# A change to a kernel

A Trainium2 kernel in raw Bass for eight cores. Each change is traced through the code before it is run; then its result is given, and at the end why.

## The inputs

From the reference program:

~~~python
kernel_name = 'mk_macaron_d2_jaxref_r4_1ac6cd'
~~~

The reference program's inputs, by name, type and shape, before any split over the cores:

~~~text
L0_attn_x: float32 [2, 2048, 256]
L0_attn_norm1_w: float32 [256]
L0_attn_norm2_w: float32 [256]
L0_attn_in_proj_w: float32 [1280, 256]
L0_attn_out_proj_w: float32 [256, 256]
L0_attn_fc_w: float32 [1024, 256]
L0_attn_proj_w: float32 [256, 1024]
L0_ffn_gamma: float32 [256]
L0_ffn_beta: float32 [256]
L0_ffn_w_q: float32 [2048, 256]
L0_ffn_keys: float32 [8, 64, 2, 128]
L0_ffn_key_in: float32 [4096, 256]
L0_ffn_key_out: float32 [4096, 256]
L1_attn_wq: float32 [16, 256, 16]
L1_attn_bq: float32 [16, 1, 16]
L1_attn_wk: float32 [16, 256, 16]
L1_attn_bk: float32 [16, 1, 16]
L1_attn_wv: float32 [16, 256, 16]
L1_attn_bv: float32 [16, 1, 16]
L1_attn_wo: float32 [256, 256]
L1_attn_bo: float32 [256]
L1_ffn_gate_W: float32 [256, 8]
L1_ffn_gate_b: float32 [8]
L1_ffn_expert_W: float32 [8, 256, 256]
L1_ffn_expert_b: float32 [8, 256]
~~~

## The kernel

This version passes the check below. Parts that the changes do not touch are left out, as marked.

~~~python
from contextlib import ExitStack
import numpy as np
import concourse.bass as bass
from concourse import mybir
F32 = mybir.dt.float32
F16 = mybir.dt.float16
BF16 = mybir.dt.bfloat16
U32 = mybir.dt.uint32
U16 = mybir.dt.uint16
ALU = mybir.AluOpType
ACT = mybir.ActivationFunctionType
AX_X = mybir.AxisListType.X
P = 128
D = 256
DH = D // P
LN_EPS = 1e-5
def wait_count(eng, sem, count):
    if count > 0:
        eng.wait_ge(sem, count)
# ... lines 20 to 53 left out
def row_statistics(c, st, NT, mean, rstd, var_eps=None, x=None, x_in=None):
    Q = NT // 4
    w = [c.sb(f"rows_w{i}", [P, NT]) for i in range(4)]
# ... lines 57 to 61 left out
    def statistics(dve):
        for t in range(NT if x_in is not None else 0):
# ... lines 64 to 67 left out
        m0, v0, m1, v1 = (st[:, 0:NT, k] for k in (1, 2, 4, 5))
# ... lines 69 to 97 left out
def peer_ffn(nc, name, x, st, ident, ident16, NALL, NT, w, yT_dram, keys_dram, x_in=None):
    gamma, beta, w_q, keysT, key_inT, key_out = w
    H, K, NK, KD = 8, 8, 64, 128
    NE = NK * NK
    NJ = NE // P
    JG = 4
    NG = NJ // JG
    HK = H * K
    S = 2 * H * NK
    HM = P // 4
    NB = 4
    MQ = P // 2 // NB
    WS = 4096.0
    KS = 64.0
# ... lines 112 to 118 stand in the diff
        keyout = c.sb("keyout", [P, 2, NJ * D], F16)
# ... lines 120 to 126 stand in the diff
            sp.dma_start(yTp[:, u % RT].rearrange("p q h n -> p (q h n)"), yT_dram[u, :, :]).then_inc(y_in[u % RT], 16)
        keys_there, keys_kept = c.sem("keys_there"), c.sem("keys_kept")
        PIECES = NALL // 2
        PIECE = NJ * D // PIECES
        assert DH * NE == NJ * D
        def piece_of(buf, part, i):
            return buf[:, part, i * PIECE:(i + 1) * PIECE]
        KEYS = tuple((buf, which, part) for which, buf in enumerate((keyin, keyout)) for part in range(2))
        with Chip(nc, name + "a") as a:
# ... lines 136 to 139 left out
            RY = 4
# ... lines 141 to 166 left out
            KEPT = NT // 2
# ... lines 168 to 185 left out
            with nc.Block() as block:
                @block.sync
                def _(sp):
                    load_rows(sp)
                    loads(sp)
                    for i in range(PAIRS):
# ... lines 192 to 197 left out
                        if i == LEAD // 2 + RY - 1:
                            for u in range(LEAD):
# ... lines 200 to 222 left out
                def _(dve):
                    statistics(dve)
                    def y_pair(i, k):
                        wait_count(dve, transposed, i - RY + 1)
                        for a in range(2):
                            t = 2 * i + a
                            ins = dve.tensor_scalar(y[:, i % RY, a, :], tile_of(x, t), mean[:, one(t)], rstd[:, one(t)],
                                                    ALU.subtract, ALU.mult)
                        ins.then_inc(y_ready, 1)
                    def stats_pair(i, k):
                        dve.wait_ge(yT_ready, i + 1)
                        for h in range(DH):
                            st = bst[:, h, i, :]
                            ins = dve.bn_stats(st, yT[:, i % RY, h, :, :].rearrange("p a n -> p (a n)"))
                        ins.then_inc(stats_done, 1)
# ... lines 238 to 307 left out
                def _(act):
                    root(act)
                    def yT_pair(i, k):
# ... lines 311 to 314 left out
                        if i < KEPT:
                            act.activation(yTh[:, i % RY, 0].rearrange("p h a n -> p (h a n)"), psT[:, i % RY, :], ACT.Copy)
                        act.activation(yT[:, i % RY].rearrange("p h a n -> p (h a n)"), psT[:, i % RY, :], ACT.Copy
                                       ).then_inc(yT_ready, 1)
                        if SPLIT_KEYS:
                            act.wait_ge(keys_in[i % RAW], 16 * (i // RAW + 1))
                            act.activation(piece_of(keyin, 0, i), raw[:, i % RAW, :], ACT.Copy, scale=KS
# ... lines 322 to 324 left out
                    for n, pairs in enumerate(FOLDS):
                        pairs_of(act, FOLDS[n - 1] if n else 2, pairs, yT_pair)
                        act.wait_ge(folded, n + 1)
                        act.activation(wc[:, n // 2, (n % 2) * 512:(n % 2 + 1) * 512], psW[:, n % 2, :],
                                       ACT.Copy).then_inc(fold_copied, 1)
# ... lines 330 to 333 left out
                    for h in range(DH):
                        act.activation(wcp[:, 0, h, :], wc[:, h, :], ACT.Identity, scale=xscale[:, h:h + 1]
                                       ).then_inc(scaled_high, 1)
                    for n in range(2):
                        act.wait_ge(shift_done, n + 1)
                        act.activation(shift_high[:, n * 512:(n + 1) * 512], psW[:, n, :], ACT.Copy, scale=KS)
                        act.activation(shift_wide[:, n * 512:(n + 1) * 512], psW[:, n, :], ACT.Copy, scale=KS
                                       ).then_inc(shift_copied, 1)
        with Chip(nc, name + "b") as b:
# ... lines 343 to 359 left out
            NC = 4
            RUN = 4
            cat = b.sb("cat", [P, NC, 2, HK], F16)
            catT = b.sb("catT", [P, 2, NC, P // 2, RUN], F16)
            iota8 = b.sb("iota8", [P, K, 2 * HK], U16)
            iota128 = b.sb("iota128", [P, P], F16)
            spot = b.sb("spot", [P, HM, NJ], F16)
            left = b.sb("left", [P, 2, HM, P], F16)
            right = b.sb("right", [P, 2, 2, HM, NJ], F16)
            A = b.sb("A", [P, 2, NJ, P])
# ... lines 370 to 374 left out
            psA = b.ps("psA", [P, 2, 512])
# ... lines 376 to 378 left out
            sims_done, sim_copied, sim_used = (
                b.sem(n) for n in ("sims_done", "sim_copied", "sim_used"))
            expo_ready, ex_ready, cat_ready, cat_turned, catT_ready = (
                b.sem(n) for n in ("expo_ready", "ex_ready", "cat_ready", "cat_turned", "catT_ready"))
            factors_ready, built, A_ready = b.sem("factors_ready"), b.sem("built"), b.sem("A_ready")
            o_done, gelu_done, prod_ready, prod_used, x_added = (
                b.sem(n) for n in ("o_done", "gelu_done", "prod_ready", "prod_used", "x_added"))
            high_ready, rest_ready, parts_ready = b.sem("high_ready"), b.sem("rest_ready"), b.sem("parts_ready")
            vec_parts_ready = b.sem("vec_parts_ready")
            neg_ready, topf_ready = b.sem("neg_ready"), b.sem("topf_ready")
# ... lines 389 to 396 stand in the diff
                return range(first, first + SPLITS.get((t, g), 0) if SPLIT_KEYS else first)
            def run(eng, step):
                for t in range(-LEAD, NT):
                    step(t, t // 2)
            def has(t):
# ... lines 402 to 408 stand in the diff
                    eng.wait_ge(vec_parts_ready, len(VEC_LOWS) * t + VEC_LOWS.index(g) + 1)
                else:
                    eng.wait_ge(parts_ready, len(LOWS) * t + LOWS.index(g) + 1)
            def before(t, g, back):
                return divmod(NG * t + g - back, NG)
            with nc.Block() as block:
                @block.gpsimd
                def _(pool):
# ... lines 417 to 419 left out
                    def step(t, i, k=None):
                        for g in range(NG):
# ... lines 422 to 427 left out
                def _(sp):
                    def load_out_keys(i):
                        wait_count(sp, out_low, i - RING + 1)
                        src = key_out.rearrange("(c j) d -> c (j d)", j=NJ)
                        sp.dma_start(G[:, i % RING, :], src[:, i * PIECE:(i + 1) * PIECE]).then_inc(out_in[i % RING], 16)
                    def step(t, i, k=None):
                        k = t % 2 if k is None else k
                        u = t + LEAD
                        if has(u) and u >= LEAD:
                            wait_count(sp, o_done, NG * (u - RT + 1))
                            load_y(sp, u)
                        if SPLIT_KEYS and t == -LEAD:
# ... lines 440 to 450 left out
                def _(pe):
                    PASSES = ((0, 0), (0, 1), (1, 0))
                    def experts(t, g, k, i):
                        if g == 0:
                            pe.wait_ge(y_in[t % RT], 16 * (t // RT + 1))
# ... lines 456 to 459 left out
                        for j in range(JG):
                            for h in range(DH):
                                at = h * NE + (g * JG + j) * P
                                for n, (kp, yp) in enumerate(PASSES):
                                    mm = pe.matmul(bank(t, g)[:, j * P:(j + 1) * P], keyin[:, kp, at:at + P],
                                                   yTp[:, t % RT, yp, h, :], start=(j == 0 and h == 0 and n == 0),
                                                   stop=(g in VEC_LOWS and n == 2), skip_group_check=True)
                        mm.then_inc(o_done, 1)
                    def subtract(t, g):
                        if t == 0 and g == 0:
                            pe.wait_ge(neg_ready, 1)
                        pe.wait_ge(high_ready, NG * t + g + 1)
                        pe.matmul(bank(t, g), neg_ident[:], GP[:, g % RING, 0, :], start=False, stop=True,
                                  skip_group_check=True).then_inc(rest_ready, 1)
                    def combine(t, g, k):
# ... lines 475 to 479 left out
                        for j in range(JG):
                            jj = g * JG + j
                            for n, (gp, kp) in enumerate(PASSES):
                                mm = pe.matmul(psX[:, k, 0:D], GP[:, g % RING, gp, j * P:(j + 1) * P],
                                               keyout[:, kp, jj * D:(jj + 1) * D],
                                               start=(jj == 0 and n == 0), stop=(jj == NJ - 1 and n == 2))
                        mm.then_inc(prod_used, 1)
                    def build(u, q):
                        h = q // (NB // 2)
                        pe.wait_ge(factors_ready, 2 * u + h + 1)
                        wait_count(pe, A_ready, NB * u + q)
                        for n in range(MQ):
                            m = (q * MQ + n) % HM
                            for part in range(2):
                                for s in range(2):
                                    rows = slice(64 * s, 64 * s + 64)
                                    mm = pe.matmul(psA[:, s, n * NJ:(n + 1) * NJ], left[rows, h, m, :],
                                                   right[rows, h, part, m, :], start=(part == 0), stop=(part == 1))
                        mm.then_inc(built, 1)
# ... lines 499 to 505 stand in the diff
                                pe.matmul(psS[:], yTp[:, u % RT, yp, h, :], wcp[:, wp, h, cols],
                                          start=(h == 0 and n == 0), stop=False)
                        pe.matmul(psS[:], shift_rows[:], shift[:, cols], start=False, stop=True).then_inc(sims_done, 1)
# ... lines 509 to 515 stand in the diff
                        mm.then_inc(cat_turned, 1)
                    def step(t, i, k=None):
                        k = t % 2 if k is None else k
# ... lines 519 to 536 stand in the diff
                        combine(NT - 1, g, 1)
                @block.scalar
                def _(act):
                    def split_high(t, g):
                        for i in splits(t, g):
                            act.wait_ge(out_in[i % RING], 16 * (i // RING + 1))
                            act.activation(piece_of(keyout, 0, i), G[:, i % RING, :], ACT.Copy, scale=KS)
                            act.activation(G[:, i % RING, :], G[:, i % RING, :], ACT.Copy, scale=KS).then_inc(out_high, 1)
                    def high(t, g):
                        act.wait_ge(prod_ready, NG * t + g + 1)
                        wait_count(act, prod_used, NG * t + g - RING + 1)
                        act.activation(GP[:, g % RING, 0, :], bank(t, g), ACT.Copy).then_inc(high_ready, 1)
# ... lines 549 to 554 stand in the diff
                        for g in range(NG):
                            split_high(t, g)
                            if has(before(t, g, 2)[0]) and before(t, g, 2)[1] in LOWS:
                                low(*before(t, g, 2))
                            if t == 0 and g == 0 and SPLIT_KEYS:
                                act.wait_ge(out_low, PIECES)
                            if has(t):
                                act.wait_ge(o_done, NG * t + g + 1)
                                wait_count(act, prod_ready, NG * t + g - RING + 1)
                                act.activation(G[:, g % RING, :], bank(t, g), ACT.Gelu, scale=1 / KS
# ... lines 565 to 597 stand in the diff
                    run(act, step)
                    high(NT - 1, NG - 1)
                    low(NT - 1, NG - 2)
                    low(NT - 1, NG - 1)
                @block.vector
                def _(dve):
                    flat = lambda ap: ap.rearrange("p h k -> p (h k)")
                    def product(t, g, k):
                        dve.wait_ge(gelu_done, NG * t + g + 1)
                        if g == 0:
                            dve.wait_ge(A_ready, NB * t + NB)
                        dve.tensor_tensor(bank(t, g), G[:, g % RING, :],
                                          A[:, k, g * JG:(g + 1) * JG, :].rearrange("p j n -> p (j n)"),
                                          ALU.mult).then_inc(prod_ready, 1)
                    def factors(u, h, stage, k):
                        ms = slice(h * HM, (h + 1) * HM)
                        def cells(ap):
                            return ap.rearrange("p m (c r) -> p m c r", r=RUN)
                        def count(width):
                            return (iota128[:, 0:width].rearrange("p (c r) -> p c r", r=RUN).unsqueeze(1)
                                    .broadcast_to([P, HM, width // RUN, RUN]))
                        def row(n, width):
                            return catT[:, k, n, ms, :].unsqueeze(2).broadcast_to([P, HM, width // RUN, RUN])
                        if stage == 0:
                            dve.wait_ge(catT_ready, u + 1)
                            wait_count(dve, built, NB * (u - 1) + (NB // 2) * (h + 1))
                            dve.tensor_tensor(cells(left[:, h]), count(P), row(0, P), ALU.is_equal)
                        elif stage == 1:
                            dve.tensor_tensor(cells(spot[:]), count(NJ), row(1, NJ), ALU.is_equal)
                        elif stage == 2:
                            dve.drain()
                            dve.tensor_tensor(cells(right[:, h, 1]), cells(spot[:]), row(3, NJ), ALU.mult)
# ... lines 630 to 671 stand in the diff
                            dve.drain()
                            dve.tensor_tensor(ixy[:].rearrange("p a n -> p (a n)"), hot[:, 0], hot[:, 1], ALU.add)
                            dve.drain()
                            dve.tensor_scalar(upper[:], ixy[:, 1, :], float(NJ), None, ALU.is_ge)
                        else:
                            twice = lambda ap: ap.unsqueeze(1).broadcast_to([P, 2, HK])
                            dve.wait_ge(ex_ready, u + 1)
# ... lines 679 to 682 left out
                            dve.scalar_tensor_tensor(out=cat[:, 0, :, :], in0=twice(ixy[:, 1, :]), scalar=float(NJ),
                                                     in1=twice(ixy[:, 0, :]), op0=ALU.is_ge, op1=ALU.add)
                            dve.scalar_tensor_tensor(out=cat[:, 1, :, :], in0=twice(upper[:]), scalar=-float(NJ),
                                                     in1=twice(ixy[:, 1, :]), op0=ALU.mult, op1=ALU.add)
                            dve.drain()
                            weighted = lambda out: dve.scalar_tensor_tensor(
                                out=out, in0=ex[:], scalar=WS, in1=inv[:].unsqueeze(1).broadcast_to([P, K, H]),
# ... lines 690 to 696 left out
                    def low(t, g):
                        dve.wait_ge(high_ready, NG * t + g + 1)
                        dve.tensor_tensor(GP[:, g % RING, 1, :], bank(t, g), GP[:, g % RING, 0, :], ALU.subtract
                                          ).then_inc(vec_parts_ready, 1)
                    def add_x(t, k):
                        dve.wait_ge(prod_used, NG * t + NG)
                        xt = tile_of(x, t)
                        dve.scalar_tensor_tensor(out=xt, in0=psX[:, k, 0:D], scalar=0.5 / (PS * KS), in1=xt,
                                                 op0=ALU.mult, op1=ALU.add).then_inc(x_added, 1)
                    def row_stats(t):
                        dve.bn_stats(st[:, t, :], x[:, t, :])
                    def step(t, i, k=None):
                        k = t % 2 if k is None else k
# ... lines 710 to 733 stand in the diff
                    add_x(NT - 1, 1)
                    dve.drain()
                    row_stats(NT - 1)
def moe_ffn(nc, name, x, st, ident, NT, w, tokens=None, x_stored=None, own=None):
    gate_w, gate_b, expert_w, expert_b = w
    E, KTOP = 8, 2
    SCORE_EPS, W_MIN = 1e-4, 0.1
    KS = 512.0
    PASSES = ((0, 0), (0, 1), (1, 0))
    GT = 4
    NGR = NT // GT
    DUOS = 2 * E // 2
    with Chip(nc, name) as c:
        mean, rstd = c.sb("mean", [P, NT]), c.sb("rstd", [P, NT])
# ... lines 748 to 786 left out
        def has(n):
            return 0 <= n < NGR
# ... lines 789 to 807 left out
        _, statistics, root = row_statistics(c, st, NT, mean, rstd)
        with nc.Block() as block:
# ... lines 810 to 894 left out
            def _(act):
                root(act)
                def copy_tiles(n, half, k):
                    act.wait_ge(turned, turns_before(n) + half + 1)
                    tiles = slice(2 * half, 2 * half + 2)
                    act.activation(yT[:, k, tiles, :, :].rearrange("p a h n -> p (a h n)"), psT[:], ACT.Copy)
                    act.activation(yTp[:, k, 0, tiles, :, :].rearrange("p a h n -> p (a h n)"), psT[:], ACT.Copy
                                   ).then_inc(turn_copied, 1)
                def copy_comb(n):
                    act.wait_ge(turned, turns_of_comb(n) + 1)
                    wait_count(act, bias_done, 2 * n)
                    act.activation(combT[:].rearrange("e a n -> e (a n)"), psT[0:E, :], ACT.Copy
                                   ).then_inc(turn_copied, 1)
                def step(n, k):
# ... lines 909 to 911 left out
                    if n == -1:
                        for h, half in WPIECES:
                            act.wait_ge(ew_in[2 * half + h], 16)
                            act.activation(ewp[:, 0, h, cols_of(half)], ew[:, h, cols_of(half)], ACT.Copy, scale=KS
# ... lines 916 to 923 left out
            def _(dve):
                statistics(dve)
                def normalise(n):
                    wait_count(dve, turned, turns_before(n - 1) + 2 if n > 0 else 0)
                    for a in range(GT):
                        t = GT * n + a
                        ins = dve.tensor_scalar(y[:, a, :], tile_of(x, t), mean[:, one(t)], rstd[:, one(t)],
                                                ALU.subtract, ALU.mult)
                    ins.then_inc(y_ready, 1)
# ... lines 933 to 943 left out
                def route_weights(n, k, piece):
# ... lines 945 to 952 left out
                    elif piece == 1:
# ... lines 954 to 974 left out
                def combine(n, u, k):
                    ep, tp = u % (E // 2), u // (E // 2)
                    for q in range(2):
# ... lines 978 to 981 left out
                        for a in range(2):
                            ta = 2 * tp + a
                            xt = tile_of(x, GT * n + ta)
                            ins = dve.scalar_tensor_tensor(out=xt, in0=psY[:, u % 2, a, q * D:(q + 1) * D],
                                                           scalar=comb[:, k, ta, e:e + 1], in1=xt,
                                                           op0=ALU.mult, op1=ALU.add)
                    ins.then_inc(duo_used, 1)
# ... lines 989 to 995 left out
                def step(n, k):
# ... lines 997 to 1005 left out
                    for u in range(DUOS):
# ... lines 1007 to 1010 left out
                        if u == 2 and has(n - 1):
                            row_stats(n - 1)
# ... lines 1013 to 1044 left out
                def row_stats(n):
                    for t in range(GT * n, GT * (n + 1) if tokens is None else GT * n):
                        dve.bn_stats(st[:, t, :], x[:, t, :])
                run(dve, step)
                row_stats(NGR - 1)
                own_part(NGR - 1)
def recurrent_block(nc, name, x, st, ident, NT, SEQ, w):
    norm1, norm2, in_projT, out_projT, fcT, projT = w
    HD = 16
# ... lines 1054 to 1056 left out
    NS = NT // GT
# ... lines 1058 to 1060 left out
    KS = 512.0
# ... lines 1062 to 1064 left out
    with Chip(nc, name) as c:
        mean, rstd, var_eps = c.sb("mean", [P, NT]), c.sb("rstd", [P, NT]), c.sb("var_eps", [P, NT])
# ... lines 1067 to 1088 left out
        FIVE = (five, odd[:].rearrange("p (f h n) -> p f h n", f=PARTS, h=DH))
# ... lines 1090 to 1099 left out
        PR = 3
# ... lines 1101 to 1146 left out
        with nc.Block() as block:
# ... lines 1148 to 1271 left out
            def _(act):
# ... lines 1273 to 1276 left out
                def copy_turned(dst, parts, base, half):
                    cols = slice(2 * half * P, 2 * (half + 1) * P)
                    src = psT[:].rearrange("p (h n) -> p h n", h=DH)
                    act.wait_ge(turned, base + half + 1)
                    act.activation(dst[:, :, cols], src, ACT.Copy)
                    act.activation(parts[:, 0, :, cols], src, ACT.Copy).then_inc(turn_copied, 1)
                def mean_square(n):
# ... lines 1284 to 1289 left out
                    act.activation(root2[:], ms[:], ACT.Sqrt, bias=r_eps[:], scale=1.0 / D).then_inc(root2_ready, 1)
                def hid_parts_high(n, m):
                    act.wait_ge(emptied, fc_base(n) + m + 1)
                    act.activation(hidp[:, 0, m, :], hid[:, m, :], ACT.Copy).then_inc(hid_high, 1)
# ... lines 1294 to 1298 left out
                def in_weights_high(hh):
                    act.wait_ge(w_scaled, hh + 1)
                    act.activation(wip[:, 0, hh, :], wi[:, hh, :], ACT.Copy, scale=KS).then_inc(w_high, 1)
                def step(n, k):
# ... lines 1303 to 1306 left out
                    if runs(n + 1):
                        wait_count(act, mixed_ready, n)
                        for m in range(TILES_P):
                            act.wait_ge(filled, proj_base(n) + m + 1)
                            dst = FIVE[1 - k][:, m // DH, m % DH, :]
                            src = psR[:, (proj_base(n) + m) % PR, :]
                            part = "qkvag"[m // DH]
                            if part in "qv":
                                ins = act.activation(dst, src, ACT.Copy, scale=1 / KS)
                            elif part == "k":
                                ins = act.activation(dst, src, ACT.Tanh, scale=1 / KS)
                            elif part == "a":
                                ins = act.activation(dst, src, ACT.Sigmoid, bias=two_bias[:], scale=1 / KS)
                            else:
                                ins = act.activation(dst, src, ACT.Sigmoid, scale=1 / KS)
                            ins.then_inc(emptied, 1)
# ... lines 1323 to 1333 left out
                    if runs(n - 1):
# ... lines 1335 to 1339 left out
                        for m in range(MF):
                            act.wait_ge(filled, fc_base(n) + m + 1)
                            act.activation(hid[:, m, :], psR[:, (fc_base(n) + m) % PR, :], ACT.Silu, scale=1 / KS).then_inc(emptied, 1)
# ... lines 1343 to 1345 left out
                    if n == -1:
                        act.wait_ge(w_scaled, DH + 1)
                        for w, parts in REST:
                            act.activation(parts[:, 0, :, :], w, ACT.Copy, scale=KS).then_inc(w_high, 1)
                run(act, step)
            @block.vector
            def _(dve):
# ... lines 1353 to 1382 left out
                def normalise(n):
                    wait_count(dve, turned, turns_h1(n - 3) + 2 if n > 0 else 0)
                    for b in range(GT):
                        t = GT * n + b
                        ins = dve.tensor_scalar(y[:, b, :], tile_of(x, t), mean[:, one(t)], scale1[:, one(t)],
                                                ALU.subtract, ALU.mult)
                    ins.then_inc(y_ready, 1)
                def second_norm(n):
# ... lines 1391 to 1395 left out
                    for b in range(GT):
                        ins = dve.tensor_scalar(h2[:, b, :], x1[:, b, :], r2[:, b:b + 1], None, ALU.mult)
                    ins.then_inc(h2_ready, 1)
# ... lines 1399 to 1501 left out
                def row_stats(n):
                    if runs(n):
                        for t in range(GT * n, GT * (n + 1)):
                            dve.bn_stats(st[:, t, :], x[:, t, :])
# ... lines 1506 to 1508 left out
def attention(nc, name, x, st, ident, identb, NB, NOWN, w, q_dram, k_dram, max_dram):
    wqk, bqk, wv, bv, woT, bo = w
    NH, HD = 16, 16
    NT = NB + NOWN
# ... lines 1513 to 1520 left out
    SCALE = float(1.0 / np.sqrt(HD))
# ... lines 1522 to 1525 left out
    NG = NT // GT
    NGK = NB // GT
    HEADS_M = P // HD
    assert NB == KB * ST and SQ == 512 and GT * P == 512
    with Chip(nc, name) as c:
        vaug = c.sb("vaug", [P, NH, NB, HD + 1])
        att = c.sb("att", [P, NH, ST, HD])
        with Chip(nc, name + "a") as a:
# ... lines 1534 to 1556 left out
            with nc.Block() as block:
# ... lines 1558 to 1561 left out
                def _(sp):
                    loads(sp)
                    for g in range(NG):
                        sp.wait_ge(split_ready, g + 1)
                        dst, at = (k_dram, g * 512) if g < NGK else (q_dram, 0)
# ... lines 1567 to 1571 left out
                    for k in range(2):
                        sp.wait_ge(stored[k], 16 * 3 * DH * len(range(k, NG, 2)))
                @block.vector
                def _(dve):
                    statistics(dve)
                    def normalise(g):
                        wait_count(dve, turned, 2 * (g - 1))
                        for q in range(GT):
                            t = g * GT + q
                            ins = dve.tensor_scalar(y[:, g % 2, q, :], x[:, t, :], mean[:, one(t)], rstd[:, one(t)],
                                                    ALU.subtract, ALU.mult)
                        ins.then_inc(y_ready, 1)
                    def values(g):
                        wide = lambda ap: ap.rearrange("p (n e) -> p n e", n=NH)
                        dve.wait_ge(v_done, g + 1)
                        for t in range(GT):
                            ins = dve.tensor_tensor(vaug[:, :, GT * g + t, 0:HD],
                                                    wide(psV[:, t // 2, (t % 2) * D:(t % 2 + 1) * D]),
                                                    wide(bv_sb[:]), ALU.add)
                        ins.then_inc(v_copied, 1)
# ... lines 1592 to 1662 left out
        LEAD = 2
        RQ = LEAD + 3
        RP = 4
        with Chip(nc, name + "b") as u_:
# ... lines 1667 to 1678 left out
            SLOTS = 4
            psA = u_.ps("psA", [P, SLOTS, 512])
# ... lines 1681 to 1688 left out
            LAG = 2
# ... lines 1690 to 1700 left out
            with nc.Block() as block:
# ... lines 1702 to 1713 left out
                def _(sp):
                    def load_rows(v):
                        wait_count(sp, keys_done, NB * (v - RQ + 1))
# ... lines 1717 to 1733 left out
                def _(pe):
# ... lines 1735 to 1752 left out
                    def values(n, t):
# ... lines 1754 to 1756 left out
                        pe.wait_ge(exp_ready, NB * n + KB * (t + 1))
# ... lines 1758 to 1762 left out
                    def turn_max(v):
                        pe.wait_ge(m_ready, v + 1)
                        slot = free_slot(("max", v))
                        pe.transpose(psA[:, slot, 0:P // 2].bitcast(BF16), mcat[:], identb[:]).then_inc(m_turned, 1)
# ... lines 1767 to 1790 left out
                def _(act):
                    for n in steps:
                        for t in range(ST):
                            if runs(n):
                                wait_count(act, pv_done, ST * n + t - RP + 1)
                                for kb in range(KB):
                                    at = NB * n + KB * t + kb
                                    act.wait_ge(keys_done, at + 1)
                                    act.activation(pt[:, (ST * n + t) % RP, kb, :], psE[:, at % 3, :], ACT.Exp,
                                                   scale=SCALE).then_inc(exp_ready, 1)
                            if t == 1 and runs(n - 1):
                                act.wait_ge(pv_done, ST * n)
                                wait_count(act, o_turned, n - 1)
                                act.activation(oS[:], psO[:], ACT.Copy).then_inc(o_copied, 1)
                @block.vector
                def _(dve):
# ... lines 1807 to 1821 left out
                    for n in steps:
                        for t in range(ST):
# ... lines 1824 to 1826 left out
                            for kb in range(KB):
                                if runs(n + LEAD):
                                    i = use_of["scores", n + LEAD, t, kb]
                                    dve.wait_ge(scores_done, KB * (ST * (n + LEAD) + t) + kb + 1)
# ... lines 1831 to 1919 left out
SEQ = 2048
# ... lines 1921 to 1924 left out
def build(nc, a, out, q_dram, k_dram, max_dram, yT_dram, keys_dram):
    tokens = out.rearrange("(t p) d -> p t d", p=P)
    x_in = a["x"].rearrange("(t p) d -> p t d", p=P)
    NALL, NB, NOWN = x_in.shape[1], SEQ // P, tokens.shape[1]
    peer = tuple(a[n] for n in ("gamma", "beta", "w_q", "keysT", "key_inT", "key_out"))
    mix = tuple(a[n] for n in ("norm1", "norm2", "in_projT", "out_projT", "fcT", "projT"))
    moe = tuple(a[n] for n in ("gate_W", "gate_b", "expert_W", "expert_b"))
    att = tuple(a[n] for n in ("wqk", "bqk", "wv", "bv", "woT", "bo"))
    with Chip(nc, "all") as c:
        x, st = c.sb("x", [P, NALL, D]), c.sb("st", [P, NALL, 6])
        ident, ident16, identb = c.sb("ident", [P, P]), c.sb("ident16", [P, P], F16), c.sb("identb", [P, P], BF16)
        out_stored = c.sem("out_stored")
        make_identities(nc, ident, ident16, identb)
        peer_ffn(nc, "peer0", x, st, ident, ident16, NALL, NALL, peer, yT_dram, keys_dram, x_in)
        recurrent_block(nc, "mix", x, st, ident, NALL, SEQ, mix)
        peer_ffn(nc, "peer1", x, st, ident, ident16, NALL, NB, peer, yT_dram, keys_dram)
        with Chip(nc, "own") as o:
            moe_ffn(nc, "moe0", x, st, ident, NB, moe, own=OwnTokens(o, a["whose"], NB))
        attention(nc, "att", x, st, ident, identb, NB, NOWN, att, q_dram, k_dram, max_dram)
        own = slice(NB, NB + NOWN)
        moe_ffn(nc, "moe1", x[:, own, :], st[:, own, :], ident, NOWN, moe, tokens, out_stored)
def kernel(L0_attn_x, L0_attn_norm1_w, L0_attn_norm2_w, L0_attn_in_proj_w, L0_attn_out_proj_w, L0_attn_fc_w,
# ... lines 1947 to 1964 left out
    B, S, _ = L0_attn_x.shape
# ... lines 1966 to 1968 left out
    for core in range(CORES):
# ... lines 1970 to 1978 left out
    q_dram = nc.dram_tensor("q_scratch", (16, 3, D // 16, own), BF16, kind="Internal").ap()
    k_dram = nc.dram_tensor("k_scratch", (16, 3, D // 16, S), BF16, kind="Internal").ap()
    max_dram = nc.dram_tensor("max_scratch", (3 * own // P, P), BF16, kind="Internal").ap()
    keys_dram = nc.dram_tensor("keys_scratch", (2, 2, P, L0_ffn_key_in.size // P), F16, kind="Internal").ap()
    yT_dram = nc.dram_tensor("yT_scratch", (B * S // P, P, 2 * D), F16, kind="Internal").ap()
# ... lines 1984 to 1986 left out
~~~

## The check

Each version is built for the chip and then run in the instruction-level simulator with its race detector on. The run must end, and the outputs must be finite and agree with the reference within bounds. A version can fail by a data race, a semaphore race, a deadlock, NaN or inf, wrong values, a read of memory that it has not written, or a refusal by the build. The simulator fills memory that was never written with NaN and refuses most reads of bytes that still belong to an earlier tile.

## Change 1, to the kernel above

~~~diff
--- before.py
+++ after.py
@@ -112,7 +112,7 @@
     PS = 16.0
     RING = 4
     LAG = 3
-    LEAD = 4
+    LEAD = 3
     with Chip(nc, name) as c:
         SPLIT_KEYS = x_in is not None
         keyin = c.sb("keyin", [P, 2, DH * NE], F16)
@@ -120,7 +120,7 @@
         wcp = c.sb("wcp", [P, 2, DH, S], F16)
         shift = c.sb("shift", [P, S], F16)
         shift_rows = c.sb("shift_rows", [P, P], F16)
-        RT = LEAD + 1
+        RT = LEAD + 2
         yTp = c.sb("yTp", [P, RT, 2, DH, P], F16)
         y_in = [c.sem(f"y_in{k}") for k in range(RT)]
         def load_y(sp, u):
@@ -389,8 +389,7 @@
             consts = b.sem("consts")
             out_in = [b.sem(f"out_in{k}") for k in range(RING)]
             out_high, out_low = b.sem("out_high"), b.sem("out_low")
-            SPLITS = {(-LEAD, NG - 1): 4, (1 - LEAD, 0): 2, (1 - LEAD, 1): 2, (1 - LEAD, 2): 2,
-                      (2 - LEAD, 0): 3, (2 - LEAD, 1): 3}
+            SPLITS = {(-LEAD, NG - 1): 9, (1 - LEAD, 4): 3, (2 - LEAD, 1): 2, (2 - LEAD, 2): 2}
             assert sum(SPLITS.values()) == PIECES and JG * P == PIECE
             def splits(t, g):
                 first = sum(n for at, n in SPLITS.items() if at < (t, g))
@@ -402,7 +401,7 @@
                 return 0 <= t < NT
             def bank(t, g):
                 return psO[:, (NG * t + g) % BANKS, :]
-            VEC_LOWS = (1, 2, 4, 5)
+            VEC_LOWS = (0, 2, 3, 5)
             LOWS = tuple(g for g in range(NG) if g not in VEC_LOWS)
             def wait_parts(eng, t, g):
                 if g in VEC_LOWS:
@@ -499,7 +498,7 @@
                     def similarities(u, s):
                         pe.wait_ge(y_in[u % RT], 16 * (u // RT + 1))
                         wait_count(pe, sim_copied, 2 * u + s)
-                        wait_count(pe, catT_ready, u - LEAD + 3)
+                        wait_count(pe, catT_ready, u - LEAD + 2)
                         cols = slice(s * 512, (s + 1) * 512)
                         for h in range(DH):
                             for n, (wp, yp) in enumerate(PASSES):
@@ -509,7 +508,7 @@
                     def turn(u):
                         pe.wait_ge(cat_ready, u + 1)
                         wait_count(pe, catT_ready, u)
-                        wait_count(pe, sim_copied, 2 * min(u - 2 + LEAD, NT))
+                        wait_count(pe, sim_copied, 2 * min(u - 1 + LEAD, NT))
                         for n in range(NC):
                             mm = pe.transpose(psI[:, n * P:(n + 1) * P], cat[:, n, :, :].rearrange("p s n -> p (s n)"),
                                               ident16[:])
@@ -519,18 +518,20 @@
                         for g in range(NG):
                             if has(t):
                                 experts(t, g, k, i)
-                            if g == 1 and has(t + 2):
+                            if g == 7 and has(t + 2):
                                 turn(t + 2)
-                            if g % 2 == 1 and has(t + 1):
-                                build(t + 1, g // 2)
+                            if g in (4, 5, 7) and has(t + 1):
+                                build(t + 1, (4, 5, 7).index(g))
                             if g >= LAG and has(t):
                                 combine(t, g - LAG, k)
                             if g < LAG and has(t - 1):
                                 combine(t - 1, NG - LAG + g, 1 - k)
-                            if g in (3, 5) and has(t + LEAD):
-                                similarities(t + LEAD, g // 5)
+                            if g in (2, 4) and has(t + LEAD):
+                                similarities(t + LEAD, g // 4)
                             if has(before(t, g, 1)[0]) and before(t, g, 1)[1] in LOWS:
                                 subtract(*before(t, g, 1))
+                            if g == 7 and has(t + 1):
+                                build(t + 1, 3)
                     run(pe, step)
                     subtract(NT - 1, NG - 1)
                     for g in range(NG - LAG, NG):
@@ -549,6 +550,12 @@
                     def low(t, g):
                         act.wait_ge(rest_ready, len(LOWS) * t + LOWS.index(g) + 1)
                         act.activation(GP[:, g % RING, 1, :], bank(t, g), ACT.Copy).then_inc(parts_ready, 1)
+                    def copy_built(u, q, k):
+                        act.wait_ge(built, NB * u + q + 1)
+                        wait_count(act, prod_ready, NG * (u - 1))
+                        dst = A[:, k, :, :].rearrange("p j (s m) -> p s j m", s=2)[:, :, :, q * MQ:(q + 1) * MQ]
+                        src = psA[:].rearrange("p s (m j) -> p s j m", j=NJ)
+                        act.activation(dst, src, ACT.Copy, scale=PS / WS).then_inc(A_ready, 1)
                     def step(t, i, k=None):
                         k = t % 2 if k is None else k
                         u = t + LEAD
@@ -565,33 +572,30 @@
                                                ).then_inc(gelu_done, 1)
                             if has(before(t, g, 1)[0]):
                                 high(*before(t, g, 1))
-                            if g == 2 and has(t + 2):
-                                v = t + 2
+                            if g == 0 and has(t + 1):
+                                v = t + 1
                                 act.wait_ge(cat_turned, v + 1)
                                 wait_count(act, factors_ready, 2 * v - 2)
                                 for s in range(2):
                                     src = psI[64 * s:64 * s + 64, 0:NC * P].rearrange("p (n s m) -> p n s m", n=NC, s=2)
-                                    ins = act.activation(catT[64 * s:64 * s + 64, k, :, :, :],
+                                    ins = act.activation(catT[64 * s:64 * s + 64, 1 - k, :, :, :],
                                                          src[:, :, s, :].unsqueeze(3).broadcast_to([64, NC, P // 2, RUN]),
                                                          ACT.Copy)
                                 ins.then_inc(catT_ready, 1)
-                            if g == 3 and has(t + 3):
-                                act.wait_ge(sim_used, t + 4)
+                            if g == 1 and has(t + 2):
+                                act.wait_ge(sim_used, t + 3)
                                 turned = topf[:].rearrange("p k r -> p r k")
                                 act.activation(turned[:, 0:H, :], topi[:, 0:H, :], ACT.Copy, scale=2.0)
                                 act.activation(turned[:, H:2 * H, :], topi[:, H:2 * H, :], ACT.Copy).then_inc(topf_ready, 1)
-                            if g % 2 == 1 and has(t + 1):
-                                q = g // 2
-                                act.wait_ge(built, NB * (t + 1) + q + 1)
-                                wait_count(act, prod_ready, NG * t)
-                                dst = A[:, 1 - k, :, :].rearrange("p j (s m) -> p s j m", s=2)[:, :, :, q * MQ:(q + 1) * MQ]
-                                src = psA[:].rearrange("p s (m j) -> p s j m", j=NJ)
-                                act.activation(dst, src, ACT.Copy, scale=PS / WS).then_inc(A_ready, 1)
-                            if g == 6 and has(t + 3):
-                                act.wait_ge(expo_ready, t + 4)
+                            if g in (4, 5, 7) and has(t + 1):
+                                copy_built(t + 1, (4, 5, 7).index(g), 1 - k)
+                            if g == 7 and has(t + 1):
+                                copy_built(t + 1, 3, 1 - k)
+                            if g == 2 and has(t + 2):
+                                act.wait_ge(expo_ready, t + 3)
                                 act.activation(ex[:], expo[:], ACT.Exp, scale=1 / KS).then_inc(ex_ready, 1)
-                            if g in (4, 7) and has(u):
-                                half = g // 7
+                            if g in (3, 5) and has(u):
+                                half = g // 5
                                 act.wait_ge(sims_done, 2 * u + half + 1)
                                 wait_count(act, sim_used, u)
                                 act.activation(sim[:, half * 512:(half + 1) * 512], psS[:], ACT.Copy).then_inc(sim_copied, 1)
@@ -630,42 +634,44 @@
                         else:
                             dve.tensor_tensor(cells(right[:, h, 0]), cells(spot[:]), row(2, NJ), ALU.mult
                                               ).then_inc(factors_ready, 1)
-                    def picks(u, g):
-                        if g == 0:
+                    def picks(u, stage):
+                        if stage == 0:
                             for r in range(2 * H):
                                 if r % H == 0:
                                     dve.wait_ge(sim_copied, 2 * u + r // H + 1)
                                 dve.max(top[:, r, :], sim[:, r * NK:(r + 1) * NK])
-                        elif g == 1:
+                        elif stage == 1:
                             dve.drain()
                             for r in range(2 * H):
                                 ins = dve.max_index(topi[:, r, :], top[:, r, :], sim[:, r * NK:(r + 1) * NK])
                             ins.then_inc(sim_used, 1)
+                        elif stage == 2:
+                            dve.drain()
                             dve.tensor_tensor(pair, top[:, 0:H, :].unsqueeze(3).broadcast_to([P, H, K, K]),
                                               top[:, H:2 * H, :].unsqueeze(2).broadcast_to([P, H, K, K]), ALU.add)
-                        elif g == 2:
                             dve.drain()
                             for r in range(H):
                                 dve.max(best[:, :, r], pair[:, r, :, :].rearrange("p a b -> p (a b)"))
-                        elif g == 3:
                             dve.drain()
                             dve.tensor_tensor(expo[:], best[:], best[:, 0:1, :].broadcast_to([P, K, H]),
                                               ALU.subtract).then_inc(expo_ready, 1)
+                        elif stage == 3:
                             for r in range(H):
                                 dve.max_index(pick[:, :, r], best[:, :, r], pair[:, r, :, :].rearrange("p a b -> p (a b)"))
-                        elif g == 4:
+                        elif stage == 4:
                             dve.drain()
                             dve.tensor_scalar(rank[:, 0, :], flat(pick[:]), 3, None, ALU.logical_shift_right)
                             dve.tensor_scalar(rank[:, 1, :], flat(pick[:]), K - 1, None, ALU.bitwise_and)
                             dve.drain()
                             dve.tensor_tensor(hot, rank[:].rearrange("p a n -> p (a n)").unsqueeze(1).broadcast_to([P, K, 2 * HK]),
                                               iota8[:], ALU.is_equal)
-                        elif g == 5:
+                        elif stage == 5:
                             dve.wait_ge(topf_ready, u + 1)
+                            dve.drain()
                             hv = hot.rearrange("p k (a r h) -> p (k a) r h", a=2, h=H)
                             of = topf[:].rearrange("p k (a h) -> p (k a) h", a=2).unsqueeze(2).broadcast_to([P, 2 * K, K, H])
                             dve.tensor_tensor(hv, hv, of, ALU.mult)
-                        elif g == 6:
+                        elif stage == 6:
                             for width in (K // 2, K // 4):
                                 dve.drain()
                                 dve.tensor_tensor(hot[:, 0:width], hot[:, 0:width], hot[:, width:2 * width], ALU.add)
@@ -710,24 +716,23 @@
                         for g in range(NG):
                             if g == LAG + 1 and has(t - 1):
                                 add_x(t - 1, 1 - k)
-                            if g == 3 and has(t + 1):
-                                factors(t + 1, 1, 3, 1 - k)
-                            if g == 7 and has(t + 2):
-                                factors(t + 2, 0, 3, k)
                             if has(t):
                                 product(t, g, k)
                                 if g - 1 in VEC_LOWS:
                                     low(t, g - 1)
-                            if g < 3 and has(t + 1):
-                                factors(t + 1, 1, g, 1 - k)
-                            if 4 <= g < 7 and has(t + 2):
-                                factors(t + 2, 0, g - 4, k)
-                            if g == LAG + 2 and (has(t - 1) or has(t + 3)):
+                            if g == 0 and has(t + 2):
+                                picks(t + 2, 2)
+                            if g < 6 and has(t + 1):
+                                factors(t + 1, g // 3, g % 3, 1 - k)
+                                if g % 3 == 2:
+                                    factors(t + 1, g // 3, 3, 1 - k)
+                            if g == LAG + 2 and has(t - 1):
                                 dve.drain()
-                                if has(t - 1):
-                                    row_stats(t - 1)
-                            if has(t + 3):
-                                picks(t + 3, g)
+                                row_stats(t - 1)
+                            if 0 < g < 6 and has(t + 2):
+                                picks(t + 2, g + 2)
+                            if g >= 6 and has(t + 3):
+                                picks(t + 3, g - 6)
                     dve.tensor_scalar(neg_ident[:], ident16[:], -1.0, None, ALU.mult).then_inc(neg_ready, 1)
                     dve.wait_ge(consts, 1)
                     run(dve, step)
~~~

### Trace

1. The hunks, in order.
 - `LEAD` 4→3 and `RT = LEAD + 2`, so RT stays 5: `yTp` slots, `y_in`, and the first trip t=-3.
 - `SPLITS` becomes 9, 3, 2, 2 over `G`, `keyout`, `out_high`, `out_low`.
 - `VEC_LOWS` becomes (0,2,3,5), so `LOWS` is (1,4,6,7): `GP` part 1, `psO` banks.
 - `similarities` and `turn` get new wait counts: `catT_ready`, `sim_copied`, `psS`, `psI`.
 - PE: turn at g=7, builds at 4, 5, 7, 7, similarities at 2, 4.
 - ACT: `copy_built`, catT at g=0 for t+1, topf at 1, ex at 2, sim copies at 3 and 5.
 - DVE: picks renumbered in stages, all factors of t+1 inside step t.

2. Sizes. NJ=32, NG=8, NB=4, MQ=16. RT is 5 before and after, so `yTp` and `y_in` do not grow. The pieces sum to 9+3+2+2=16, as 4+2+2+2+3+3 did, and the assertion holds. No new tile is allocated.

3. Keys. `splits` gives 0..8 at (-3,7), 9..11 at (-2,4), 12,13 at (-1,1) and 14,15 at (-1,2). The dict is in ascending order. Can nine pieces in one slot exceed RING=4? ACT waits `out_in[i % RING]` for piece 4. `load_out_keys(4)` waits `out_low` ≥ 1, which follows piece 0's `out_high` inside the same loop. ACT incremented that already, so no printed cycle exists. The pool body and SP lines 440 to 450 are left out. `act.wait_ge(out_low, PIECES)` at (0,0) comes after the last piece, before Gelu writes `G`.

4. y loads in the second block. SP at t≥0 loads u=t+3 after `o_done` ≥ 8(t-1), meaning experts of tile t-2 are finished. Slot u%5 held exactly tile t-2. The similarities of that tile ran earlier on PE. At t=0 the wait is nil and slot 3 is unused; at t=2 the count is 8 for tile 0. This agrees.

5. The initial y loads. `if i == LEAD // 2 + RY - 1` now fires at i=4 instead of i=5, and `range(LEAD)` asks for tiles 0,1,2, hence pairs 0 and 1. Is pair 1 stored in `yT_dram` by then? If the order came only from reuse of a four-slot ring, i=4 would prove pair 0 alone. The stores, their semaphores and any wait in the loop body (lines 192 to 197, 200 on) are left out. The question stays open: LEAD is now odd while the condition rounds down.

6. Sim chain for u=t+3. PE (t,2) issues half 0 after `sim_copied` ≥ 2u, from ACT (t-1,5). ACT (t,3) copies it after `sim_used` ≥ u, from DVE `picks(t+2,1)` at (t-1,7). PE (t,4) half 1 waits 2u+1; ACT (t,5) copies. DVE (t,6) waits 2u+2. First trip t=-3: all on tile 0, no product blocks it. Every producer stands earlier.

7. `psS` against `psI`. `turn(t+2)` waits `sim_copied` ≥ 2(t+4), i.e. tiles to t+3, copied at ACT (t,5); turn is at PE (t,7). For t=-2 this is 4, tiles 0 and 1. Near the end `min(..., NT)` caps it. The next similarities, u=t+4, wait `catT_ready` ≥ t+3, which is the drain of that turn at ACT (t+1,0). Both directions are closed.

8. catT. ACT (t,0) handles v=t+1 after `cat_turned` ≥ t+2, from PE (t-1,7), and `factors_ready` ≥ 2t, all of tile t-1. It writes `catT[..., 1 - k]`, v's parity, and factors receives 1-k. Tile 0: turn at (-2,7), catT at (-1,0), index 0. Parity matches.

9. Factors and builds. `left[:, 0]` at DVE (t,0) waits `built` ≥ 4t+2, from PE (t-1,5); half 1 at (t,3) waits 4t+4, from PE (t-1,7). `factors_ready` for half 0 arrives at (t,2), before build 0 at PE (t,4). Half 1 arrives at (t,5), before build 2 at (t,7). Build 3 waits for A copy 2 at ACT (t,7). Does that hang? PE between builds does `combine(t,4)`, needing ACT low at (t,6), and `subtract(t,6)`, needing high at ACT (t,7), which precedes `copy_built(t+1,2)`. It progresses. `copy_built` waits `prod_ready` ≥ 8t, so products of t-1 have left that A buffer. On spot, stage 2 still opens with a drain.

10. Picks. `picks(u,2)` opens with a drain, covering top from (t-1,6). Stage 3 reads `best` and `pair`, which the drain before the expo subtraction covers; stage 4 drains for `pick`. Stage 5 has a new drain after `topf_ready`. Stages still run 0..7 for one tile before the next starts, so overlays between them keep their order. Stage 7 at (t,5) overwrites `cat`; is turn(t+1) over? `factors(t+1,0,0)` already waited `catT_ready` ≥ t+2, which implies it.

11. Cross-engine picks. topf(t+2) at ACT (t,1) waits `sim_used` ≥ t+3 from DVE (t-1,7), after the last read of topf at (t-1,3). That increment fires at completion on a FIFO queue. `topi` is rewritten at (t,7), after stage 5 waited topf. expo at DVE (t,0) follows stage 7 at (t-1,5), which waited `ex_ready`. ex at ACT (t,2) needs `expo_ready` t+3 from DVE (t,0). All have producers.

12. Low parts. DVE low(t,0) runs at (t,1) after high at ACT (t,1), which needs product(t,0). low(t,5) runs at (t,6); high(t,5) at ACT (t,6) follows `copy_built(t+1,1)`, fed by PE (t,5). LOWS 4: subtract at PE (t,5), ACT low at (t,6), combine at PE (t,7). Groups 6 and 7 remain in LOWS, so the two tail lows still match, and counts use `len(...)` and `index`. PE tests `stop` against the same tuple.

13. PE (t,7) runs `turn(t+2)`, waiting `cat_ready` t+3 from DVE (t,5). DVE there needs ex, topf and Gelu(t,5), none of which waits on PE (t,7). No cycle. Last trip t=NT-1: no build, turn or similarity; add_x and row_stats are followed by the tail with its drain.

14. Weighing. Every printed chain closes with counts that match. The riskiest access is the load of tile 2 from `yT_dram` at i=4, whose ordering lies in left-out lines; if it fails, it would be a DRAM data race met early. Of the printed new accesses, the shared `psI`/`psS` timing is the boldest, closed by `wait_count(pe, catT_ready, u - LEAD + 2)` and the new `sim_copied` count. The forecast is a pass, with real doubt from the odd LEAD.

Verdict before the run: it passes the check (chance of passing: 62 in 100).

### Result

The version passed the check. It also gave the right result on a Trainium2 chip.

## Why change 1 passed

A near version failed with a data race:

~~~text
RaceCondition: Single-core race (core 0)
READ(peer0b_pairs) without proper synchronization with prior op WRITE(peer0b_pairs) which is DVE instruction #195, but this READ is only synchronized with DVE instructions through #194.
Prior Instruction I-22960 : DVE TensorTensor out=[dt.float16@peer0b_pairs_set:[[1024, 128], [1, 1024]]] in=[dt.uint16@peer0b_rank_set:[[128, 128], [0, 8], [1, 128]], dt.uint16@peer0b_iota8_set:[[1024, 128], [1, 1024]]] op=AluOpType.is_equal 
[cut]
~~~

From that version to this one:

~~~diff
--- before.py
+++ after.py
@@ -668,4 +668,5 @@
                         elif stage == 5:
                             dve.wait_ge(topf_ready, u + 1)
+                            dve.drain()
                             hv = hot.rearrange("p k (a r h) -> p (k a) r h", a=2, h=H)
                             of = topf[:].rearrange("p k (a h) -> p (k a) h", a=2).unsqueeze(2).broadcast_to([P, 2 * K, K, H])
@@ -726,8 +727,7 @@
                                 if g % 3 == 2:
                                     factors(t + 1, g // 3, 3, 1 - k)
-                            if g == LAG + 2 and (has(t - 1) or has(t + 3)):
+                            if g == LAG + 2 and has(t - 1):
                                 dve.drain()
-                                if has(t - 1):
-                                    row_stats(t - 1)
+                                row_stats(t - 1)
                             if 0 < g < 6 and has(t + 2):
                                 picks(t + 2, g + 2)
~~~

The likeliest place to break was `hot` on the vector engine. Stage 4 of `picks` writes it with `ALU.is_equal` against `iota8[:]`, and stage 5 multiplies it in place.

Before the change, stage 4 ran at g=4 and stage 5 at g=5. The `dve.drain()` under `if g == LAG + 2` ran between them. Now `picks(t + 2, g + 2)` puts the stages at g=2 and g=3, so the g=5 drain comes after both. What runs between them is the product of g=3, a vector low for group 2 and factors stage 0. None of these drains, and `topf_ready` comes from the scalar engine, whose copy waits only for `sim_used`.

The `dve.drain()` added after that wait closes the gap. The near version lacks it and still has the old guard at g=5. Its message names the `is_equal` write of `peer0b_pairs`, DVE instruction #195, with the read ordered only through #194. The reader is cut from the message and is likely the stage 5 multiply.

The rule comes from the Trainium skill's Vector engine page: the automatic pipeline flush does not make a same-engine read-after-write safe. The message shows that the checker applies it.

The trace in hindsight. The forecast was right. Step 10 decided it: it saw that stage 5 "has a new drain after `topf_ready`", though it did not spell out that the g=5 drain now comes too late for stage 5. Steps 6 to 9 and 11 to 13 recount correctly. 

Step 5 left open whether pair 1 is stored when tile 2 is loaded at i=4. Its deciding lines are left out, and the result settles that doubt for this version in the simulator. Steps 3 and 13 also rested partly on left-out lines, namely the pool body and the `cat_ready` increment.

To carry over. When software-pipelined vector stages move to other loop slots, list every drain that lay between a write and its same-engine read, including one placed for another purpose, and check that one still lies between them.
